# Three-slot staging of gathered token rows in the MoE stage (xg tile, arena layout behind it, gather loop on GpSimd)

A Trainium2 kernel in raw Bass, reviewed for correctness before it was run.

## The reference

~~~python
import numpy as np
import jax
import jax.numpy as jnp
def _softmax(x, axis=-1):
    return jax.nn.softmax(x, axis=axis)
def _gelu(x):
    return jax.nn.gelu(x, approximate=True)
def _silu(x):
    return jax.nn.silu(x)
def _sigmoid(x):
    return jax.nn.sigmoid(x)
def _layernorm(x, axis=-1, eps=1e-05):
    m = jnp.mean(x, axis=axis, keepdims=True)
    v = jnp.var(x, axis=axis, keepdims=True)
    return (x - m) / jnp.sqrt(v + eps)
def _scatter_add(tgt, idx, src, axis=0):
    return tgt.at[idx].add(src)
def _segment_sum(src, seg, n):
    return jax.ops.segment_sum(src, seg, n)
kernel_name = 'mk_gps_d1_gnn_r8_f167b3'
def setup_inputs(seed: int=0):
    np.random.seed(seed)
    _w = jnp.asarray
    def _rec_inputs():
        import jax
        import jax.numpy as jnp
        _gk = jax.random.key(seed)
        x = -0.0001126 + 1 * jax.random.normal(jax.random.fold_in(_gk, 1), (1250, 768), jnp.float32)
        _s = jax.random.randint(jax.random.fold_in(_gk, 2), (20000,), 0, 1250, jnp.int32)
        _d = jax.random.randint(jax.random.fold_in(_gk, 3), (20000,), 0, 1250, jnp.int32)
        _loop = jnp.arange(1250, dtype=jnp.int32)
        src = jnp.concatenate([_s, _d, _loop])
        dst = jnp.concatenate([_d, _s, _loop])
        _o = jnp.argsort(dst, stable=True)
        src = src[_o]
        dst = dst[_o]
        return (x, src, dst)
    x, src, dst = _rec_inputs()
    def _L0_gnn_setup():
        import jax, jax.numpy as jnp
        import numpy as np
        N = 1250
        E = 12500
        D = 768
        H = 1536
        EPS_MSG = 1e-07
        EPS_BN = 1e-05
        def segment_softmax(logits, seg, num_segments):
            m = jax.ops.segment_max(logits, seg, num_segments=num_segments)
            m = jnp.where(jnp.isfinite(m), m, 0.0)
            e = jnp.exp(logits - m[seg])
            s = jax.ops.segment_sum(e, seg, num_segments=num_segments)
            return e / (s[seg] + 1e-16)
        key = jax.random.key(seed)
        ks = jax.random.split(key, 8)
        x = jax.random.normal(ks[0], (N, D), dtype=jnp.float32)
        edge_index = jax.random.randint(ks[1], (2, E), 0, N, dtype=jnp.int32)
        batch = jnp.zeros((N,), dtype=jnp.int32)
        t = jnp.asarray(1.0, dtype=jnp.float32)
        s1 = 1.0 / np.sqrt(D)
        s2 = 1.0 / np.sqrt(H)
        W1 = jax.random.uniform(ks[2], (D, H), jnp.float32, -s1, s1)
        b1 = jax.random.uniform(ks[3], (H,), jnp.float32, -s1, s1)
        bn_gamma = jnp.ones((H,), jnp.float32)
        bn_beta = jnp.zeros((H,), jnp.float32)
        bn_mean = jnp.zeros((H,), jnp.float32)
        bn_var = jnp.ones((H,), jnp.float32)
        W2 = jax.random.uniform(ks[4], (H, D), jnp.float32, -s2, s2)
        b2 = jax.random.uniform(ks[5], (D,), jnp.float32, -s2, s2)
        return {'x': x, 'edge_index': edge_index, 'batch': batch, 't': t, 'W1': W1, 'b1': b1, 'bn_gamma': bn_gamma, 'bn_beta': bn_beta, 'bn_mean': bn_mean, 'bn_var': bn_var, 'W2': W2, 'b2': b2}
    _L0_gnn_all = _L0_gnn_setup()
    _L0_gnn_in = {k: v for k, v in _L0_gnn_all.items() if k in ('t', 'W1', 'b1', 'bn_gamma', 'bn_beta', 'bn_mean', 'bn_var', 'W2', 'b2')}
    del _L0_gnn_all
    def _L0_mix_setup():
        import jax, jax.numpy as jnp
        import numpy as np
        DIM = 768
        HEADS = 12
        DH = DIM // HEADS
        M = 256
        EPS = 0.0001
        def softmax_kernel(data, proj, is_query):
            data_normalizer = data.shape[-1] ** (-0.25)
            ratio = proj.shape[0] ** (-0.5)
            data_dash = jnp.einsum('bhsd,md->bhsm', data_normalizer * data, proj)
            diag = 0.5 * data_normalizer ** 2 * jnp.sum(data * data, axis=-1, keepdims=True)
            if is_query:
                stab = jnp.max(data_dash, axis=-1, keepdims=True)
            else:
                stab = jnp.max(data_dash, axis=(-2, -1), keepdims=True)
            stab = jax.lax.stop_gradient(stab)
            return ratio * (jnp.exp(data_dash - diag - stab) + EPS)
        key = jax.random.key(seed)
        kx, kq, kk, kv, ko, kp = jax.random.split(key, 6)
        B, S = (8, 512)
        w_scale = DIM ** (-0.5)
        return {'x': jax.random.normal(kx, (B, S, DIM), jnp.float32), 'Wq': jax.random.normal(kq, (DIM, DIM), jnp.float32) * w_scale, 'Wk': jax.random.normal(kk, (DIM, DIM), jnp.float32) * w_scale, 'Wv': jax.random.normal(kv, (DIM, DIM), jnp.float32) * w_scale, 'Wo': jax.random.normal(ko, (DIM, DIM), jnp.float32) * w_scale, 'proj': jax.random.normal(kp, (M, DH), jnp.float32)}
    _L0_mix_all = _L0_mix_setup()
    _L0_mix_in = {k: v for k, v in _L0_mix_all.items() if k in ('Wq', 'Wk', 'Wv', 'Wo', 'proj')}
    del _L0_mix_all
    def _L0_ffn_setup():
        import jax, jax.numpy as jnp
        import numpy as np
        S, B, DIM = (1024, 4, 768)
        N_EXPERTS = 8
        HID = 256
        key = jax.random.key(seed)
        ks = jax.random.split(key, 6)
        scale = 0.02
        return {'hidden_states': jax.random.normal(ks[0], (S, B, DIM), dtype=jnp.float32), 'router_w': jax.random.normal(ks[1], (DIM, N_EXPERTS), dtype=jnp.float32) * scale, 'router_b': jnp.zeros((N_EXPERTS,), dtype=jnp.float32), 'w1': jax.random.normal(ks[2], (N_EXPERTS, DIM, HID), dtype=jnp.float32) * scale, 'w2': jax.random.normal(ks[3], (N_EXPERTS, DIM, HID), dtype=jnp.float32) * scale, 'w3': jax.random.normal(ks[4], (N_EXPERTS, HID, DIM), dtype=jnp.float32) * scale}
    _L0_ffn_all = _L0_ffn_setup()
    _L0_ffn_in = {k: v for k, v in _L0_ffn_all.items() if k in ('router_w', 'router_b', 'w1', 'w2', 'w3')}
    del _L0_ffn_all
    return {'x': x, 'src': src, 'dst': dst, 'L0_gnn_t': _L0_gnn_in['t'], 'L0_gnn_W1': _L0_gnn_in['W1'], 'L0_gnn_b1': _L0_gnn_in['b1'], 'L0_gnn_bn_gamma': _L0_gnn_in['bn_gamma'], 'L0_gnn_bn_beta': _L0_gnn_in['bn_beta'], 'L0_gnn_bn_mean': _L0_gnn_in['bn_mean'], 'L0_gnn_bn_var': _L0_gnn_in['bn_var'], 'L0_gnn_W2': _L0_gnn_in['W2'], 'L0_gnn_b2': _L0_gnn_in['b2'], 'L0_mix_Wq': _L0_mix_in['Wq'], 'L0_mix_Wk': _L0_mix_in['Wk'], 'L0_mix_Wv': _L0_mix_in['Wv'], 'L0_mix_Wo': _L0_mix_in['Wo'], 'L0_mix_proj': _L0_mix_in['proj'], 'L0_ffn_router_w': _L0_ffn_in['router_w'], 'L0_ffn_router_b': _L0_ffn_in['router_b'], 'L0_ffn_w1': _L0_ffn_in['w1'], 'L0_ffn_w2': _L0_ffn_in['w2'], 'L0_ffn_w3': _L0_ffn_in['w3']}
def reference(x, src, dst, L0_gnn_t, L0_gnn_W1, L0_gnn_b1, L0_gnn_bn_gamma, L0_gnn_bn_beta, L0_gnn_bn_mean, L0_gnn_bn_var, L0_gnn_W2, L0_gnn_b2, L0_mix_Wq, L0_mix_Wk, L0_mix_Wv, L0_mix_Wo, L0_mix_proj, L0_ffn_router_w, L0_ffn_router_b, L0_ffn_w1, L0_ffn_w2, L0_ffn_w3):
    import jax
    import jax.numpy as jnp
    def _L0_gnn_ref(x, edge_index, batch, t, W1, b1, bn_gamma, bn_beta, bn_mean, bn_var, W2, b2):
        import jax, jax.numpy as jnp
        import numpy as np
        N = 1250
        E = 12500
        D = 768
        H = 1536
        EPS_MSG = 1e-07
        EPS_BN = 1e-05
        def segment_softmax(logits, seg, num_segments):
            m = jax.ops.segment_max(logits, seg, num_segments=num_segments)
            m = jnp.where(jnp.isfinite(m), m, 0.0)
            e = jnp.exp(logits - m[seg])
            s = jax.ops.segment_sum(e, seg, num_segments=num_segments)
            return e / (s[seg] + 1e-16)
        src, dst = (edge_index[0], edge_index[1])
        msg = jax.nn.relu(x[src]) + EPS_MSG
        alpha = segment_softmax(msg * t, dst, N)
        agg = jax.ops.segment_sum(msg * alpha, dst, num_segments=N)
        out = agg + x
        z = out @ W1 + b1
        z = (z - bn_mean) * jax.lax.rsqrt(bn_var + EPS_BN) * bn_gamma + bn_beta
        z = jax.nn.relu(z)
        z = z @ W2 + b2
        return x + z
    def _L0_mix_ref(x, Wq, Wk, Wv, Wo, proj):
        import jax, jax.numpy as jnp
        import numpy as np
        DIM = 768
        HEADS = 12
        DH = DIM // HEADS
        M = 256
        EPS = 0.0001
        def softmax_kernel(data, proj, is_query):
            data_normalizer = data.shape[-1] ** (-0.25)
            ratio = proj.shape[0] ** (-0.5)
            data_dash = jnp.einsum('bhsd,md->bhsm', data_normalizer * data, proj)
            diag = 0.5 * data_normalizer ** 2 * jnp.sum(data * data, axis=-1, keepdims=True)
            if is_query:
                stab = jnp.max(data_dash, axis=-1, keepdims=True)
            else:
                stab = jnp.max(data_dash, axis=(-2, -1), keepdims=True)
            stab = jax.lax.stop_gradient(stab)
            return ratio * (jnp.exp(data_dash - diag - stab) + EPS)
        B, S, _ = x.shape
        def split_heads(t):
            return t.reshape(B, S, HEADS, DH).transpose(0, 2, 1, 3)
        q = split_heads(x @ Wq)
        k = split_heads(x @ Wk)
        v = split_heads(x @ Wv)
        qp = softmax_kernel(q, proj, is_query=True)
        kp = softmax_kernel(k, proj, is_query=False)
        k_sum = jnp.sum(kp, axis=2)
        d_inv = 1.0 / jnp.einsum('bhsm,bhm->bhs', qp, k_sum)
        ctx = jnp.einsum('bhsm,bhsd->bhmd', kp, v)
        out = jnp.einsum('bhsm,bhmd,bhs->bhsd', qp, ctx, d_inv)
        out = out.transpose(0, 2, 1, 3).reshape(B, S, DIM)
        return out @ Wo
    def _L0_ffn_ref(hidden_states, router_w, router_b, w1, w2, w3):
        import jax, jax.numpy as jnp
        import numpy as np
        S, B, DIM = (1024, 4, 768)
        N_EXPERTS = 8
        HID = 256
        s, b, h = hidden_states.shape
        route = jax.nn.softmax(hidden_states @ router_w + router_b, axis=2)
        max_prob = jnp.max(route, axis=2).reshape(-1, 1)
        max_ind = jnp.argmax(route, axis=2).reshape(-1)
        x = hidden_states.reshape(-1, h)
        out = jnp.zeros_like(x)
        for e in range(N_EXPERTS):
            mask = (max_ind == e)[:, None]
            xe = jnp.where(mask, x, 0.0)
            oe = jax.nn.silu(xe @ w1[e]) * (xe @ w2[e]) @ w3[e]
            out = out + jnp.where(mask, oe, 0.0)
        out = out.astype(jnp.bfloat16) * max_prob
        return out.reshape(s, b, h)
    edge_index = jnp.stack([src, dst])
    batch0 = jnp.zeros((1250,), jnp.int32)
    xn = _layernorm(x, axis=-1)
    x = x + _L0_gnn_ref(xn, edge_index, batch0, L0_gnn_t, L0_gnn_W1, L0_gnn_b1, L0_gnn_bn_gamma, L0_gnn_bn_beta, L0_gnn_bn_mean, L0_gnn_bn_var, L0_gnn_W2, L0_gnn_b2) + _L0_mix_ref(xn[None], L0_mix_Wq, L0_mix_Wk, L0_mix_Wv, L0_mix_Wo, L0_mix_proj)[0]
    x = x + _L0_ffn_ref(_layernorm(x, axis=-1)[None], L0_ffn_router_w, L0_ffn_router_b, L0_ffn_w1, L0_ffn_w2, L0_ffn_w3)[0]
    return x
_drawn_inputs = setup_inputs
def setup_inputs(seed=0):
    import zlib
    import numpy as np
    out = dict(_drawn_inputs(seed))
    spreads = {'L0_gnn_bn_gamma': (1.0, 0.2),
     'L0_gnn_bn_beta': (0.0, 0.41),
     'L0_gnn_bn_mean': (0.0, 0.382),
     'L0_gnn_bn_var': (1.0, 0.6),
     'L0_ffn_router_b': (0.0, 0.8)}
    factors = {'L0_gnn_b1': 8.0,
     'L0_gnn_b2': 7.981,
     'L0_mix_Wq': 8.0,
     'L0_mix_Wk': 8.0,
     'L0_mix_Wv': 3.879,
     'L0_mix_Wo': 4.174,
     'L0_mix_proj': 8.0,
     'L0_ffn_router_w': 8.0,
     'L0_ffn_w1': 8.0,
     'L0_ffn_w2': 8.0,
     'L0_ffn_w3': 8.0}
    for name, (base, spread) in spreads.items():
        noise = np.random.default_rng([zlib.crc32(name.encode()), seed]).standard_normal(out[name].shape)
        drawn = base * np.exp(spread * noise) if base else spread * noise
        out[name] = jnp.asarray(drawn.astype(out[name].dtype))
    for name, factor in factors.items():
        out[name] = (out[name] * factor).astype(out[name].dtype)
    return out
~~~

## The kernel before

This version passed the check below.

Parts that the change does not touch are left out, as marked.

~~~python
import concourse.bass as bass
from concourse import mybir
from contextlib import ExitStack
F32, F32R = mybir.dt.float32, mybir.dt.float32r
BF16, FP16, I32 = mybir.dt.bfloat16, mybir.dt.float16, mybir.dt.int32
ALU = mybir.AluOpType
ACT = mybir.ActivationFunctionType
X_AXIS = mybir.AxisListType.X
class Chain:
    def __init__(self, eng, sem):
        self.eng, self.sem, self.start, self.n = eng, sem, 0, 0
    def at(self, start):
        self.start, self.n = start, 0
    def __call__(self, ins):
        self.n += 1
        ins.then_inc(self.sem, 1)
        self.eng.wait_ge(self.sem, self.start + self.n)
def build(nc, x, src, dst, t, W1, b1, gamma, beta, mean, var, W2, b2, Wq, Wk, Wv, Wo, proj,
          router_w, router_b, w1, w2, w3, out):
    N, D = x.shape
    P = 125
    BLK = N // P
    PAIRS = BLK // 2
    K = D // 128
    M, DH = proj.shape
    HEADS = D // DH
    HP = HEADS // 2
    RATIO = M ** -0.5
    NORM = DH ** -0.25
    EPS = 1e-4
    BANKS = [(0, 512), (512, 1024), (1024, N)]
    E = src.shape[0]
    ET = 324
    GT = 4
    EG = ET // GT
    ER, PADV = ET // 3, 5000
    HID = W1.shape[1]
    HC = HID // 128
    HALF = D // 2
    NE, _, FH = w1.shape
    FC = FH // 128
    SB = 17
    SLOTS = SB * 128
    SHIFT = 60.0
# ... lines 45 to 47 left out
    with ctx:
        def sem(name):
            return ctx.enter_context(nc.semaphore(name))
        def sems(name, n):
            return [sem(f"{name}{i}") for i in range(n)]
        ARENA = 212800
        arena = ctx.enter_context(nc.sbuf_tensor("arena", [128, ARENA], mybir.dt.uint8))
# ... lines 55 to 72 left out
        O_X = 15360
        O_T = O_X + 60032
        O_V = O_T + 30720
        O_C = O_V + 33024
        O_W = O_C + 60064
# ... lines 78 to 123 left out
        logit = const("logit", [128, BLK, NE], F32)
        prob = const("prob", [128, BLK], F32)
        best = const("best", [128, BLK], F32)
        pos = const("pos", [128, BLK], F32)
        quo = const("quo", [128, BLK], F32)
        k128 = const("k128", [128, SB], F32)
        upto = const("upto", [128, SB], F32)
        down = const("down", [128, NE], F32)
        nblk = const("nblk", [128, NE], F32)
        endb = const("endb", [128, NE], F32)
        tokid = const("tokid", [128, BLK], F32)
        idxy = const("idxy", [128, BLK], I32)
        tok = const("tok", [128, SB], I32)
        expf = const("expf", [1, SB], F32)
        expi = const("expi", [1, SB], I32)
        r_x = Region(O_X, O_T)
        XTh = r_x("XTh", [128, K, N], F32R)
        XTl = r_x("XTl", [128, K, N], F32R)
        attT = at("attT", [128, K, N], F32, O_T)
        r_c = Region(O_C, O_W)
        xin = r_c("xin", [128, BLK, D], F32)
        xn = at("xn", [128, BLK, D], F32, O_T)
        praw = r_c("praw", [128, 2, 128], F32)
        pscaled = r_c("pscaled", [128, 2 * M], F32)
        edi = r_c("edi", [128, 2, 3, 128], I32)
        edf = r_c("edf", [128, 2, 3, 128], F32)
        emask = r_c("emask", [16, 2, ET], F32)
        r_v = Region(O_V, O_C)
        wraw = r_v("wraw", [128, 3, K, 128], F32)
        wh = r_v("wh", [128, 3, K, 128], F32R)
        wl = r_v("wl", [128, 3, K, 128], F32R)
        V = r_v("V", [128, BLK, 2, DH + 1], F32)
        r_c = Region(O_C, O_W)
        KTh = r_c("KTh", [128, N], F32R)
        KTl = r_c("KTl", [128, N], F32R)
        QTh = r_c("QTh", [128, N], F32R)
        QTl = r_c("QTl", [128, N], F32R)
        VT = r_c("VT", [128, N], F32)
        sq = r_c("sq", [128, N], F32)
        kp = r_c("kp", [128, 2, BLK, M], F32)
        ctxT = r_c("ctxT", [128, 2 * M], F32)
        att = r_c("att", [128, BLK, 128], F32)
        r_w = Region(O_W, ARENA)
        qe = r_w("qe", [128, 2, 2, M], F32)
        qpT = r_w("qpT", [128, 2, 2, 2, P], F32)
        ctxs = r_w("ctxs", [128, 2, 2, DH + 1], F32)
        projh = r_w("projh", [128, 2 * M], F32R)
        projl = r_w("projl", [128, 2 * M], F32R)
        CT = at("CT", [128, BLK, N], F32R, O_C)
        crow = at("crow", [128, 2, N], F32, O_C + 50016)
        r_w = Region(O_W, ARENA)
        ohs = r_w("ohs", [128, GT, N], BF16)
        ohd = r_w("ohd", [128, GT, P], BF16)
        dist = r_w("dist", [128, GT, P], BF16)
        r_v = Region(O_V, O_V + 3 * 9216)
        r_c = Region(O_C, O_C + 50016)
        woh = [r_v("woh0", [128, K, HALF], F32R), r_c("woh1", [128, K, HALF], F32R)]
        wol = [r_v("wol0", [128, K, HALF], F32R), r_c("wol1", [128, K, HALF], F32R)]
        woraw = r_v("woraw", [128, K, HALF], F32)
        atth = r_c("atth", [128, 2, K, P], F32R)
        attl = r_c("attl", [128, 2, K, P], F32R)
        rtile = r_c("rtile", [128, 2, HALF], F32)
        b2row = r_c("b2row", [128, D], F32)
        r_t = Region(O_T, O_C)
        parts = [[r_t(f"{n}{u}", [128, BLK, 128], F32R) for n in ("Eh", "El", "Mh", "Ml")] for u in range(2)]
        Ef = r_t("Ef", [128, BLK, 128], F32)
        msg = r_t("msg", [128, 2, BLK, 128], F32)
        w1raw = r_t("w1raw", [128, 2, K, 128], F32)
        r_w = Region(O_W, ARENA)
        rec = r_w("rec", [128, N], F32)
        agg = r_w("agg", [128, N], F32)
        r_t = Region(O_T, O_T + 12288)
        w1h = r_t("w1h", [128, 2, K, 128], F32R)
        w1l = r_t("w1l", [128, 2, K, 128], F32R)
        HT = at("HT", [128, HC, N], F32, O_C)
        w2h = [at("w2h0", [128, HC, HALF], F32R, O_T + 12288), at("w2h1", [128, HC, HALF], F32R, O_X)]
        w2l = [at("w2l0", [128, HC, HALF], F32R, O_T + 30720), at("w2l1", [128, HC, HALF], F32R, O_X + 18432)]
        hth = [at("hth0", [128, HC, P], F32R, O_T + 49152), at("hth1", [128, HC, P], F32R, O_X + 36864)]
        htl = [at("htl0", [128, HC, P], F32R, O_T + 55168), at("htl1", [128, HC, P], F32R, O_X + 42880)]
        w2raw = at("w2raw", [128, 2, 3, HALF], F32, O_W)
        rtile2 = at("rtile2", [128, 2, HALF], F32, O_W + 9216)
        x1 = at("x1", [128, BLK, D], F32, O_T + 12288)
        xn2 = at("xn2", [128, 2, D], F32, O_T + 43008)
        r_x = Region(O_X + 49152, O_T)
        xn2T = r_x("xn2T", [128, 2, K, P], F32)
        stats2 = r_x("stats2", [128, BLK, 12], F32)
        mv2 = r_x("mv2", [128, BLK, 2], F32)
        sd2 = r_x("sd2", [128, BLK], F32)
        cmpk = r_x("cmpk", [128, BLK, 16], F32)
        cmpe = r_x("cmpe", [128, NE, BLK], F32)
        cmpb = r_x("cmpb", [1, SB, NE], F32)
        sume = r_x("sume", [128, BLK, NE], F32)
        qtok = r_x("qtok", [128, BLK, SB], F32)
        onehot = r_x("onehot", [128, BLK, NE], F32)
        carry = r_x("carry", [128, BLK + 1, NE], F32)
        w12raw = [at("w12raw0", [128, K, 2 * FH], F32, O_X), None]
        w3raw = [at("w3raw0", [128, FC, D], F32, O_X + 12288), None]
        w12h = [at("w12h0", [128, K, 2 * FH], F32R, O_X + 18432), None]
        w12l = [at("w12l0", [128, K, 2 * FH], F32R, O_X + 30720), None]
        w3h = [at("w3h0", [128, FC, D], F32R, O_X + 43008), None]
        w3l = [at("w3l0", [128, FC, D], F32R, O_T), None]
        r_f = Region(O_T + 49152, ARENA)
        w12raw[1] = r_f("w12raw1", [128, K, 2 * FH], F32)
        w3raw[1] = r_f("w3raw1", [128, FC, D], F32)
        w12h[1] = r_f("w12h1", [128, K, 2 * FH], F32R)
        w12l[1] = r_f("w12l1", [128, K, 2 * FH], F32R)
        w3h[1] = r_f("w3h1", [128, FC, D], F32R)
        w3l[1] = r_f("w3l1", [128, FC, D], F32R)
        xg = r_f("xg", [128, 2, D], F32)
        rhot = at("rhot", [128, BLK, 128], F32, O_T + 49152 + 55296)
        xgh = r_f("xgh", [128, 2, K, 128], F32R)
        xgl = r_f("xgl", [128, 2, K, 128], F32R)
        gate = r_f("gate", [128, FH], F32)
        hid = r_f("hid", [128, FH], F32)
        hidh = r_f("hidh", [128, FC, 128], F32R)
        hidl = r_f("hidl", [128, FC, 128], F32R)
        yb = r_f("yb", [128, 2, D], BF16)
        yg = at("yg", [128, BLK, D], BF16, O_T + 49152)
        PS = ctx.enter_context(nc.psum_tensor("PS", [128, 4096], F32))
        PA = PS[:, 0:1536]
        PB = PS[:, 1536:3072]
        KBANK = (6, 7, 3, 4)
        def bank(i):
            return PS[:, 512 * i:512 * (i + 1)]
        res_d = nc.dram_tensor("res_scratch", (N, D), F32).ap()
        def blocks(ap):
            return ap.rearrange("(b p) d -> p b d", p=P)
        x_b, res_b = blocks(x), blocks(res_d)
        xn2_d = nc.dram_tensor("xn2_scratch", (N, D), F32).ap()
        y_d = nc.dram_tensor("expert_out_scratch", (SLOTS, D), BF16).ap()
        def cols_by_k(w):
            return w.rearrange("(k p) n -> p k n", p=128)
        s_x = sems("s_x", PAIRS)
        s_cst = sem("s_cst")
        s_par = sem("s_par")
        s_pre = sem("s_pre")
        EDGE_COLS, BN_ROWS, EDGE_ROWS, LIMITS, PROJ_T, MAX_T, STAB = range(1, 8)
        s_prd = sem("s_prd")
        EDGE_F, EDGE_COL_D, EDGE_MM, EDGE_EL, BN_D, LIM_I, PROJ_D, GMAX_D, MROW_D, STAB_D = 1, 3, 5, 6, 7, 8, 9, 10, 11, 12
        s_var = sem("s_var")
        s_sd = sem("s_sd")
        s_xn = sem("s_xn")
        s_xt = sem("s_xt")
        s_xth = sem("s_xth")
        s_xtl = sem("s_xtl")
        s_b2 = sem("s_b2")
        c_dve = sem("c_dve")
        c_pool = sem("c_pool")
        s_turn = sem("s_turn")
        s_wl = sem("s_wl")
        s_wsp = sem("s_wsp")
        s_w0h = sem("s_w0h")
        s_wok = sem("s_wok")
        s_kps = sem("s_kps")
        s_kh = sem("s_kh")
        s_kl = sem("s_kl")
        s_vps = sem("s_vps")
        s_vt = sem("s_vt")
        s_qps = sem("s_qps")
        s_qh = sem("s_qh")
        s_ql = sem("s_ql")
        s_kd = sem("s_kd")
        s_kdc = sem("s_kdc")
        s_kdg = sem("s_kdg")
        s_ksum = sem("s_ksum")
        s_kmT = sem("s_kmT")
        s_dg = sem("s_dg")
        s_stb = sem("s_stb")
        s_kb = sem("s_kb")
        s_ke = sem("s_ke")
        s_stc = sem("s_stc")
        s_kf = sem("s_kf")
        s_vtp = sem("s_vtp")
        s_v = sem("s_v")
        s_cx = sem("s_cx")
        s_cxs = sem("s_cxs")
        s_qdg = sem("s_qdg")
        s_qd = sem("s_qd")
        s_qb = sem("s_qb")
        s_qe = sem("s_qe")
        s_qt = sem("s_qt")
        s_qp = sem("s_qp")
        s_o = sem("s_o")
        s_at = sem("s_at")
        s_aT = sem("s_aT")
        s_as = sem("s_as")
        s_out = sem("s_out")
        s_pad = sem("s_pad")
        s_e = sem("s_e")
        s_bnv = sem("s_bnv")
        s_oh = sem("s_oh")
        s_od = sem("s_od")
        s_ab = sem("s_ab")
        s_ohf = sem("s_ohf")
        s_cn = sem("s_cn")
        s_cr = sem("s_cr")
        s_ct = sem("s_ct")
        s_cs = sem("s_cs")
        s_wor = sem("s_wor")
        s_woh = sem("s_woh")
        s_wol = sem("s_wol")
        s_ath = sem("s_ath")
        s_atl = sem("s_atl")
        s_ow = sem("s_ow")
# ... lines 328 to 367 left out
        SHIFTED, ONE_HOT, EXPERTS, SLOTS_D = range(1, 5)
# ... lines 369 to 377 left out
        s_g = sems("s_g", 2)
        s_gt = sem("s_gt")
        s_gh = sem("s_gh")
        s_gl = sem("s_gl")
# ... lines 382 to 397 left out
        def _(sp):
# ... lines 399 to 456 left out
            def store_norm2(b):
                sp.wait_ge(s_xn2, b + 1)
                sp.dma_start(blocks(xn2_d)[:, b], xn2[0:P, b % 2]).then_inc(s_xn2s[b % 2], 16)
            residual(0, res_b, rtile2, s_r2l, s_r2s)
            for n in range(2 * BLK):
# ... lines 462 to 466 left out
                elif n + 1 < 2 * BLK:
                    sp.wait_ge(s_r2, n)
                    sp.dma_start(rtile2[0:P, (n + 1) % 2], res_b[:, b + 1, HALF:D]).then_inc(s_r2l[(n + 1) % 2], 16)
                if n >= BLK + 2:
                    store_norm2(n - BLK - 2)
                if h == 0:
                    sp.wait_ge(s_r2, n + 1)
                    sp.dma_start(res_b[:, b, 0:HALF], rtile2[0:P, n % 2]).then_inc(s_r2s[n % 2], 16)
                if n == BLK:
                    for i in range(2):
                        sp.wait_ge(s_r2s[i], 16 * (BLK // 2))
                    sp.wait_ge(s_o2, BLK)
                    sp.dma_start(x1[0:P, :, 0:HALF], res_b[:, :, 0:HALF]).then_inc(s_x1l, 16)
            for b in range(BLK - 2, BLK):
                store_norm2(b)
            sp.wait_ge(s_route, EXPERTS)
            def load_expert(n, u, again=True):
                e = nc.sync.value_load(expi[0:1, bass.ds(n, 1)], min_val=0, max_val=NE - 1)
                if again:
                    sp.wait_ge(s_fl, n - 1)
                sp.dma_start(w12raw[u][:, :, 0:FH], w1[bass.ds(e, 1)].rearrange("a (k p) h -> p (a k) h", p=128)).then_inc(s_fr[u], 16)
                sp.dma_start(w12raw[u][:, :, FH:2 * FH], w2[bass.ds(e, 1)].rearrange("a (k p) h -> p (a k) h", p=128)).then_inc(s_fr[u], 16)
                if again:
                    sp.wait_ge(s_f3, n - 1)
                sp.dma_start(w3raw[u][:], w3[bass.ds(e, 1)].rearrange("a (k p) h -> p (a k) h", p=128)).then_inc(s_f3r[u], 16)
            for u in range(2):
                load_expert(u, u, again=False)
            with sp.Fori(1, SB // 2) as i:
                for u in range(2):
                    load_expert(i * 2 + u, u)
            load_expert(SB - 1, 0)
            for b in range(BLK):
                sp.wait_ge(s_fin, b + 1)
                sp.dma_start(blocks(out)[0:112, b], x1[0:112, b]).then_inc(s_out, 16)
                sp.dma_start(blocks(out)[112:P, b], x1[112:P, b]).then_inc(s_out, 16)
            sp.wait_ge(s_out, 32 * BLK)
        @block.gpsimd
        def _(pool):
            chain = Chain(pool, c_pool)
            nc.gpsimd.memset(ident[:], 0.0).then_inc(c_pool, 1)
            nc.gpsimd.memset(ones[:], 1.0).then_inc(c_pool, 1)
            nc.gpsimd.iota(minus[:], [[-1, N]], base=0, channel_multiplier=0, allow_small_or_imprecise_dtypes=True).then_inc(s_cst, 1)
            nc.gpsimd.iota(gidx[:], [[1, EG], [0, GT]], base=0, channel_multiplier=0, allow_small_or_imprecise_dtypes=True).then_inc(s_cst, 1)
            nc.gpsimd.iota(blo[:], [[0, 1]], base=0, channel_multiplier=P, allow_small_or_imprecise_dtypes=True).then_inc(s_cst, 1)
            nc.gpsimd.memset(zeros[:], 0.0).then_inc(s_cst, 1)
            nc.gpsimd.iota(k128[:], [[128, SB]], base=0, channel_multiplier=0, allow_small_or_imprecise_dtypes=True).then_inc(s_cst, 1)
            nc.gpsimd.iota(upto[:], [[1, SB]], base=0, channel_multiplier=0, allow_small_or_imprecise_dtypes=True).then_inc(s_cst, 1)
            nc.gpsimd.iota(down[:], [[-1, NE]], base=NE, channel_multiplier=0, allow_small_or_imprecise_dtypes=True).then_inc(s_cst, 1)
            nc.gpsimd.iota(tokid[:], [[P, BLK]], base=0, channel_multiplier=1, allow_small_or_imprecise_dtypes=True).then_inc(s_cst, 1)
            nc.gpsimd.memset(eps5[:], 1e-5).then_inc(s_cst, 1)
            nc.gpsimd.memset(vsum[:, :, DH:DH + 1], RATIO * EPS * BLK).then_inc(s_cst, 1)
            pool.wait_ge(c_pool, 2)
            nc.gpsimd.affine_select(out=ident[:], in_=ident[:], compare_op=ALU.not_equal, fill=1.0, base=0,
                                    pattern=[[-1, 128]], channel_multiplier=1).then_inc(s_cst, 1)
            nc.gpsimd.affine_select(out=tri[:], in_=ones[:], compare_op=ALU.is_gt, fill=0.0, base=0,
                                    pattern=[[1, 128]], channel_multiplier=-1).then_inc(s_cst, 1)
            pool.sem_inc(s_wsp, 1)
            pool.wait_ge(s_wok, 1)
            pool.sem_inc(s_wsp, 1)
            with pool.Fori(1, HP) as j:
                pool.wait_ge(s_wl, 48 * j + 48)
                pool.wait_ge(s_qps, 3 * j)
                pool.sem_inc(s_turn, 1)
                chain.at(1 + j)
                chain(nc.gpsimd.tensor_copy(wh[:], wraw[:]))
                nc.gpsimd.tensor_tensor(wl[:], wraw[:], wh[:].bitcast(F32), ALU.subtract).then_inc(s_wok, 1)
                pool.wait_ge(s_wok, j + 1)
                pool.sem_inc(s_wsp, 1)
            pool.wait_ge(s_wor, 16)
            nc.gpsimd.tensor_copy(woh[0][:], woraw[:]).then_inc(s_woh, 1)
            pool.wait_ge(s_woh, 1)
            nc.gpsimd.tensor_tensor(wol[0][:], woraw[:], woh[0][:].bitcast(F32), ALU.subtract).then_inc(s_wol, 1)
            def messages(c):
                u = c % 2
                pool.wait_ge(s_ml[u], 16 * (c // 2 + 1))
                for b in range(BLK):
                    ins = nc.gpsimd.tensor_scalar(msg[0:P, u, b, :], msg[0:P, u, b, :], rstd[0:P, b:b + 1], shift[0:P, b:b + 1], ALU.mult, ALU.add)
                chain(ins)
                nc.gpsimd.tensor_scalar(msg[0:P, u], msg[0:P, u], 0.0, None, ALU.max).then_inc(s_ms, 1)
            chain.at(1 + HP)
            messages(0)
            messages(1)
            for c in range(K):
                u = c % 2
                if c >= 2:
                    messages(c)
                pool.wait_ge(s_eh, c + 1)
                nc.gpsimd.tensor_tensor(parts[u][1][0:P], Ef[0:P], parts[u][0][0:P].bitcast(F32), ALU.subtract)
                pool.wait_ge(s_mh, c + 1)
                nc.gpsimd.tensor_tensor(parts[u][3][0:P], msg[0:P, u], parts[u][2][0:P].bitcast(F32), ALU.subtract).then_inc(s_ep, 1)
            for i in range(2):
                pool.wait_ge(s_xn2s[i], 16 * PAIRS)
            pool.wait_ge(s_tok, 1)
            def gather(n):
                if n < SB:
                    if n >= 2:
                        pool.wait_ge(s_gt, n - 1)
                    nc.gpsimd.indirect_dma_start(out=xg[:, n % 2, :], out_offset=None, in_=xn2_d,
                                                 in_offset=bass.IndirectOffsetOnAxis(ap=tok[:, n:n + 1], axis=0)).then_inc(s_g[n % 2], 16)
            gather(0)
            for n in range(SB):
                u = n % 2
                gather(n + 1)
                pool.wait_ge(s_f3h, n + 1)
                nc.gpsimd.tensor_tensor(w3l[u][:], w3raw[u][:], w3h[u][:].bitcast(F32), ALU.subtract).then_inc(s_f3, 1)
            for i in range(2):
                pool.wait_ge(s_ys[i], 16 * (SB // 2 + 2 - i))
            for b in range(BLK):
                nc.gpsimd.indirect_dma_start(out=yg[0:P, b, :], out_offset=None, in_=y_d,
                                             in_offset=bass.IndirectOffsetOnAxis(ap=idxy[0:P, b:b + 1], axis=0)).then_inc(s_g[b // PAIRS], 16)
        @block.scalar
        def _(act):
            for dup in range(2):
                act.dma_start(praw[:, :, 64 * dup:64 * dup + 64], proj.rearrange("(c p) d -> p c d", p=128)).then_inc(s_par, 16)
            for i, row in enumerate((gamma, beta, mean, var, b1)):
                act.dma_start(bnr[HC * i:HC * i + HC, :], row.rearrange("(a n) -> a n", n=128)).then_inc(s_par, 16)
            act.dma_start(tb[:], t.rearrange("(a n) -> a n", a=1).to_broadcast([128, 1])).then_inc(s_par, 16)
            act.wait_ge(s_cst, 16)
            def deviation(h):
                act.wait_ge(s_var, PAIRS * (h + 1))
                nc.scalar.activation(stdev[0:P, PAIRS * h:PAIRS * (h + 1)], meanvar[0:P, PAIRS * h:PAIRS * (h + 1), 1],
                                     ACT.Sqrt, bias=eps5[0:P, :]).then_inc(s_sd, 1)
            deviation(0)
            for b in range(BLK):
                if b == PAIRS:
                    deviation(1)
                    act.wait_ge(s_pre, BN_ROWS)
                    nc.scalar.activation(bns[:, 0, :], bank(7)[:, 3 * HC:4 * HC], ACT.Sqrt, bias=eps5[:]).then_inc(s_bnv, 1)
                for i in range(2):
                    act.wait_ge(s_xt, 2 * b + i + 1)
                    nc.scalar.activation(XTh[:, 3 * i:3 * i + 3, P * b:P * b + P],
                                         bank(2 * (b % 2) + i)[:, 0:375].rearrange("p (k n) -> p k n", k=3),
                                         ACT.Copy).then_inc(s_xth, 1)
                if b == 6:
                    act.wait_ge(s_wl, 48)
                    nc.scalar.activation(wh[:], wraw[:], ACT.Copy).then_inc(s_w0h, 1)
            act.wait_ge(s_prd, LIM_I)
            turns = turn_limits(nc.scalar)
            offsets = turn_offsets(nc.scalar)
            def norm2(b):
                act.wait_ge(s_v2, b + 1)
                nc.scalar.activation(sd2[0:P, b:b + 1], mv2[0:P, b, 1:2], ACT.Sqrt, bias=eps5[0:P, :]).then_inc(s_sd2, 1)
            def put_norm2(b):
                act.wait_ge(s_x2t, b + 1)
                if b >= 2:
                    act.wait_ge(s_lg, b - 1)
                for c in range(2):
                    ins = nc.scalar.activation(xn2T[:, b % 2, 3 * c:3 * c + 3], bank((2, 5)[b % 2] + c)[:, 0:375].rearrange("p (k n) -> p k n", k=3),
                                               ACT.Copy)
                ins.then_inc(s_x2s, 1)
            with act.Fori(0, HP) as j:
                act.wait_ge(s_vps, 3 * j + 3)
                nc.scalar.activation(VT[:], PA[:, 0:N], ACT.Copy).then_inc(s_vt, 1)
                for n, (c0, c1) in enumerate(BANKS):
                    act.wait_ge(s_kps, 3 * j + n + 1)
                    nc.scalar.activation(KTh[:, c0:c1], PB[:, c0:c1], ACT.Copy)
                    nc.scalar.activation(sq[:, c0:c1], PB[:, c0:c1], ACT.Square).then_inc(s_kh, 1)
                for b in range(BLK):
                    act.wait_ge(s_kb, BLK * j + b + 1)
                    for a in range(2):
                        ins = nc.scalar.activation(kp[0:P, a, b, :], bank(KBANK[b % 4])[0:P, M * a:M * a + M], ACT.Exp,
                                                   bias=kneg[0:P, b, a:a + 1])
                    ins.then_inc(s_ke, 1)
                act.wait_ge(s_kdg, j + 1)
                for n, (c0, c1) in enumerate(BANKS):
                    act.wait_ge(s_qps, 3 * j + n + 1)
                    nc.scalar.activation(QTh[:, c0:c1], PB[:, c0:c1], ACT.Copy)
                    nc.scalar.activation(sq[:, c0:c1], PB[:, c0:c1], ACT.Square).then_inc(s_qh, 1)
                    if n == 1:
                        act.wait_ge(s_stc, j + 1)
                        for a in range(2):
                            ins = nc.scalar.activation(kfac[0:P, :, a], kexp[0:P, :, a], ACT.Exp, bias=nstab[0:P, a:a + 1])
                        ins.then_inc(s_kf, 1)
                def put_attT(b):
                    act.wait_ge(s_aT, BLK * j + b + 1)
                    nc.scalar.activation(attT[:, bass.ds(j, 1), P * b:P * b + P],
                                         bank(4 + b % 2)[:, 0:P].rearrange("p (a n) -> p a n", a=1),
                                         ACT.Copy).then_inc(s_as, 1)
                for u in range(BLK):
                    act.wait_ge(s_qb, BLK * j + u + 1)
                    if u >= 2:
                        act.wait_ge(s_qt, BLK * j + u - 1)
                    for a in range(2):
                        ins = nc.scalar.activation(qe[0:P, u % 2, a, :], bank(6 + u % 2)[0:P, M * a:M * a + M],
                                                   ACT.Exp, bias=qbias[0:P, u % 2, a:a + 1])
                    ins.then_inc(s_qe, 1)
                    if u == 2:
                        act.wait_ge(s_cx, 2 * j + 1)
                        nc.scalar.activation(ctxT[0:DH + 1, :], bank(3)[0:DH + 1, :], ACT.Copy).then_inc(s_cxs, 1)
                    if u == 3:
                        act.wait_ge(s_cx, 2 * j + 2)
                        nc.scalar.activation(ctxs[:], bank(3)[:, 0:260].rearrange("p (a c d) -> p a c d", a=2, c=2),
                                             ACT.Copy).then_inc(s_cxs, 1)
# ... lines 660 to 780 left out
            def rows_parts(n, u):
                act.wait_ge(s_gt, n + 1)
                act.wait_ge(s_up, n + 1)
                for c in range(2):
# ... lines 785 to 831 left out
        def _(dve):
# ... lines 833 to 840 left out
            def edge_columns():
                dve.wait_ge(s_pre, EDGE_COLS)
                nc.vector.tensor_scalar(dneg[:], bank(4)[:, 0:ET], -1.0, None, ALU.mult).then_inc(s_prd, 1)
                nc.vector.tensor_scalar(sneg[:], bank(5)[:, 0:ET], -1.0, None, ALU.mult).then_inc(s_prd, 1)
                nc.vector.tensor_reduce(tmm[0:ER, 0, :], edf[0:ER, 0], X_AXIS, ALU.min).then_inc(s_prd, 1)
                nc.vector.tensor_reduce(tmm[0:ER, 1, :], edf[0:ER, 0], X_AXIS, ALU.max).then_inc(s_prd, 1)
            def edge_ranges():
                dve.wait_ge(s_pre, EDGE_ROWS)
                chain(nc.vector.tensor_scalar(emask[0:BLK, 0], bank(5)[0:BLK, 0:ET], blo[0:BLK], None, ALU.is_ge))
                chain(nc.vector.tensor_scalar(emask[0:BLK, 1], bank(4)[0:BLK, 0:ET], blo[0:BLK], float(P), ALU.subtract, ALU.is_lt))
                chain(nc.vector.tensor_tensor(emask[0:BLK, 0], emask[0:BLK, 0], emask[0:BLK, 1], ALU.mult))
# ... lines 852 to 857 left out
                chain(nc.vector.reduce_max(emax[0:BLK, 1:2], emask[0:BLK, 1], X_AXIS))
                chain(nc.vector.tensor_scalar(elim[0:BLK, 1:2], emax[0:BLK, 0:1], 1.0, None, ALU.max))
                chain(nc.vector.tensor_scalar(elim[0:BLK, 0:1], emax[0:BLK, 1:2], -1.0, float(EG), ALU.mult, ALU.add))
                chain(nc.vector.tensor_scalar(elim[0:BLK, 2:3], elim[0:BLK, 1:2], -1.0, None, ALU.add))
                chain(nc.vector.tensor_tensor(elim[0:BLK, 0:1], elim[0:BLK, 0:1], elim[0:BLK, 2:3], ALU.min))
                nc.vector.tensor_tensor(elim[0:BLK, 2:3], elim[0:BLK, 1:2], elim[0:BLK, 0:1], ALU.subtract).then_inc(s_prd, 1)
# ... lines 864 to 886 left out
            for h in range(2):
# ... lines 888 to 895 left out
                if h == 1:
                    nc.vector.tensor_scalar(twice[0:P], rstd[0:P], 1.0, None, ALU.add)
                    chain(nc.vector.scalar_tensor_tensor(out=shift[0:P], in0=meanvar[0:P, :, 0], scalar=-1.0, in1=rstd[0:P],
                                                         op0=ALU.mult, op1=ALU.mult))
                for b in range(PAIRS * h, PAIRS * (h + 1)):
                    normalise(b)
                    if b >= 1:
                        low_parts(b - 1)
                    {0: edges_to_float, 2: edge_columns, 4: edge_ranges, 6: batch_norm, 7: edge_limits}.get(b, lambda: None)()
            low_parts(BLK - 1)
            dve.wait_ge(s_w0h, 1)
# ... lines 907 to 909 left out
            for a in range(2):
                chain(nc.vector.tensor_scalar(pscaled[64 * a:64 * a + 64, M * a:M * a + M], bank(6)[64 * a:64 * a + 64, 0:M],
                                              NORM, None, ALU.mult))
            chain(nc.vector.tensor_copy(projh[:], pscaled[:]))
            nc.vector.tensor_tensor(projl[:], pscaled[:], projh[:].bitcast(F32), ALU.subtract).then_inc(s_prd, 1)
            dve.wait_ge(s_prd, PROJ_D)
            nc.vector.reduce_max(gmax[:], XTh[:].bitcast(F32).rearrange("p k n -> p (k n)"), X_AXIS).then_inc(s_prd, 1)
            def route():
# ... lines 918 to 920 left out
                nc.vector.tensor_copy(sume[0:P], logit[0:P]).then_inc(s_route, 1)
                chain(nc.vector.tensor_scalar(logit[0:P], logit[0:P], 0.0, None, ALU.is_equal))
                chain(nc.vector.tensor_tensor(logit[0:P], logit[0:P], down[0:P].unsqueeze(1).to_broadcast(grid), ALU.mult))
                chain(nc.vector.reduce_max(best[0:P], logit[0:P], X_AXIS))
# ... lines 925 to 940 left out
                chain(nc.vector.reduce_sum(expf[:], cmpb[:], X_AXIS))
                chain(nc.vector.tensor_scalar(expf[:], expf[:], float(NE - 1), None, ALU.min))
                nc.vector.tensor_copy(expi[:], expf[:]).then_inc(s_route, 1)
                chain(nc.vector.tensor_tensor(nblk[0:P], endb[0:P], nblk[0:P], ALU.subtract))
                chain(nc.vector.tensor_scalar(nblk[0:P], nblk[0:P], 128.0, None, ALU.mult))
                chain(nc.vector.tensor_tensor(sume[0:P], bank(5)[0:P, 0:BLK * NE].rearrange("p (b e) -> p b e", b=BLK), carry[0:P, 0:BLK], ALU.add))
                chain(nc.vector.tensor_tensor(sume[0:P], sume[0:P], nblk[0:P].unsqueeze(1).to_broadcast(grid), ALU.add))
# ... lines 948 to 972 left out
            PER = 6 + 3 * BLK
            with dve.Fori(0, HP) as j:
# ... lines 975 to 981 left out
                for u in range(BLK):
                    dve.wait_ge(s_kd, BLK * j + u + 1)
                    chain(nc.vector.reduce_max(kmax[0:P, u], bank(KBANK[u % 4])[0:P, :].rearrange("p (a m) -> p a m", a=2), X_AXIS))
                    nc.vector.tensor_scalar(kneg[0:P, u], kmax[0:P, u], -1.0, None, ALU.mult).then_inc(s_kb, 1)
                chain(nc.vector.reduce_max(km[0:P], kmax[0:P].rearrange("p b a -> p a b"), X_AXIS))
                nc.vector.sem_inc(s_ksum, 1)
# ... lines 988 to 992 left out
                chain(nc.vector.reduce_sum(vsum[0:P, :, 0:DH], PA[0:P, 0:1280].rearrange("p (b a d) -> p a d b", b=BLK, a=2), X_AXIS))
                chain(nc.vector.tensor_scalar(vsum[0:P, :, 0:DH], vsum[0:P, :, 0:DH], RATIO * EPS, None, ALU.mult))
                low_bank(QTl, QTh, s_qh, s_ql, 0)
                dve.wait_ge(s_kmT, j + 1)
                chain(nc.vector.reduce_max(gmx[0:2, :], bank(6)[0:2, 0:P], X_AXIS))
                nc.vector.tensor_scalar(dg[0:2, :], ident[0:2, 0:2], gmx[0:2, :], None, ALU.mult).then_inc(s_dg, 1)
                low_bank(QTl, QTh, s_qh, s_ql, 1)
                dve.wait_ge(s_stb, j + 1)
                nc.vector.tensor_scalar(nstab[0:P, :], bank(7)[0:P, 0:2], -1.0, None, ALU.mult).then_inc(s_stc, 1)
                low_bank(QTl, QTh, s_qh, s_ql, 2)
                dve.wait_ge(s_kf, j + 1)
                for b0, b1 in ((0, 8), (8, BLK)):
                    nc.vector.scalar_tensor_tensor(out=V[0:P, b0:b1, :, 0:DH],
                                                   in0=PA[0:P, 128 * b0:128 * b1].rearrange("p (b a d) -> p b a d", b=b1 - b0, a=2),
                                                   scalar=RATIO, in1=kfac[0:P, b0:b1].unsqueeze(3).to_broadcast([P, b1 - b0, 2, DH]),
                                                   op0=ALU.mult, op1=ALU.mult)
                nc.vector.tensor_scalar(V[0:P, :, :, DH], kfac[0:P], RATIO, None, ALU.mult).then_inc(s_v, 1)
                dve.wait_ge(s_qdg, j + 1)
                chain(nc.vector.tensor_copy(qdiag[0:P], bank(5)[0:P, 256:276].rearrange("p (b a) -> p b a", a=2)))
# ... lines 1012 to 1071 left out
            for b in range(BLK):
                if b in (3, 6):
                    exponentials(b // 6)
                with dve.Fori(turns[b], turns[b + 1]) as n:
                    g = nc.s_assert_within(n + offsets[b], 0, EG - 1, skip_runtime_bounds_check_because="turns map to groups first .. end - 1 of the block, all within the list")
                    for u in range(GT):
                        dve.wait_ge(s_ohf, n * GT + u + 1)
                        if u % 2:
                            nc.vector.tensor_scalar(ohd[:, u, :], minus[:, P * b:P * b + P], dneg[:, bass.ds(g * GT + u, 1)], None, ALU.is_equal)
                        nc.vector.tensor_scalar(ohs[:, u, :], minus[:], sneg[:, bass.ds(g * GT + u, 1)], None, ALU.is_equal).then_inc(s_oh, 1)
            for c in range(K):
                if c >= 1:
                    exponentials(c + 1)
                dve.wait_ge(s_sum, 2 * c + 1)
                chain(nc.vector.tensor_scalar(rec[:], PS[:, 0:N], 1e-37, None, ALU.max))
                nc.vector.sem_inc(s_sumr, 1)
                chain(nc.vector.reciprocal(rec[:], rec[:]))
# ... lines 1089 to 1187 left out
        def _(pe):
# ... lines 1189 to 1471 left out
            def turn_rows(n, u, i):
                pe.wait_ge(s_g[u], i * 16 + 16)
                pe.wait_ge(s_gl, n + 1)
                for k in range(K):
                    ins = nc.tensor.transpose(bank(k // 3)[:, 128 * (k % 3):128 * (k % 3) + 128], xg[:, u, 128 * k:128 * k + 128], ident[:])
                ins.then_inc(s_gt, 1)
            def up(n, u):
                pe.wait_ge(s_gl, n + 2)
# ... lines 1480 to 1523 left out
_INS = ['x', 'src', 'dst', 'L0_gnn_t', 'L0_gnn_W1', 'L0_gnn_b1', 'L0_gnn_bn_gamma', 'L0_gnn_bn_beta', 'L0_gnn_bn_mean',
        'L0_gnn_bn_var', 'L0_gnn_W2', 'L0_gnn_b2', 'L0_mix_Wq', 'L0_mix_Wk', 'L0_mix_Wv', 'L0_mix_Wo', 'L0_mix_proj',
        'L0_ffn_router_w', 'L0_ffn_router_b', 'L0_ffn_w1', 'L0_ffn_w2', 'L0_ffn_w3']
def kernel(**inputs):
# ... lines 1528 to 1533 left out
    for name in _INS:
# ... lines 1535 to 1538 left out
        args.append(nc.dram_tensor(f"in_{name}_dram", a.shape, _mybir.dt.from_np(a.dtype), kind="ExternalInput").ap())
    out = nc.dram_tensor("out_0_dram", (1250, 768), _mybir.dt.float32, kind="ExternalOutput").ap()
# ... lines 1541 to 1544 left out
~~~

## The change

The expert stage gathers 128 token rows per slot block from `xn2_d` into `xg`, and TensorE transposes them from there. The change deepens `xg` from two slots to three through a constant `XG`. The gather for block n then waits only for the transposes of block n - 3 rather than n - 2. GpSimd should stall less on `s_gt`, and the row gathers can run further ahead of TensorE.

~~~diff
--- before.py
+++ after.py
@@ -215,8 +215,9 @@
         sume = r_x("sume", [128, BLK, NE], F32)
         qtok = r_x("qtok", [128, BLK, SB], F32)
         onehot = r_x("onehot", [128, BLK, NE], F32)
         carry = r_x("carry", [128, BLK + 1, NE], F32)
+        XG = 3
         w12raw = [at("w12raw0", [128, K, 2 * FH], F32, O_X), None]
         w3raw = [at("w3raw0", [128, FC, D], F32, O_X + 12288), None]
         w12h = [at("w12h0", [128, K, 2 * FH], F32R, O_X + 18432), None]
         w12l = [at("w12l0", [128, K, 2 * FH], F32R, O_X + 30720), None]
@@ -228,9 +229,9 @@
         w12h[1] = r_f("w12h1", [128, K, 2 * FH], F32R)
         w12l[1] = r_f("w12l1", [128, K, 2 * FH], F32R)
         w3h[1] = r_f("w3h1", [128, FC, D], F32R)
         w3l[1] = r_f("w3l1", [128, FC, D], F32R)
-        xg = r_f("xg", [128, 2, D], F32)
+        xg = r_f("xg", [128, XG, D], F32)
         rhot = at("rhot", [128, BLK, 128], F32, O_T + 49152 + 55296)
         xgh = r_f("xgh", [128, 2, K, 128], F32R)
         xgl = r_f("xgl", [128, 2, K, 128], F32R)
         gate = r_f("gate", [128, FH], F32)
@@ -558,11 +559,11 @@
                 pool.wait_ge(s_xn2s[i], 16 * PAIRS)
             pool.wait_ge(s_tok, 1)
             def gather(n):
                 if n < SB:
-                    if n >= 2:
-                        pool.wait_ge(s_gt, n - 1)
-                    nc.gpsimd.indirect_dma_start(out=xg[:, n % 2, :], out_offset=None, in_=xn2_d,
+                    if n >= XG:
+                        pool.wait_ge(s_gt, n - XG + 1)
+                    nc.gpsimd.indirect_dma_start(out=xg[:, n % XG, :], out_offset=None, in_=xn2_d,
                                                  in_offset=bass.IndirectOffsetOnAxis(ap=tok[:, n:n + 1], axis=0)).then_inc(s_g[n % 2], 16)
             gather(0)
             for n in range(SB):
                 u = n % 2
~~~

## The check

The check is the build for the chip, then a run in the instruction-level simulator with its race detector on. The run must end, and the outputs must be finite and agree with the reference within bounds. The ways it can end:

A. it passes
B. a data race: two accesses to the same memory (SBUF, PSUM or DRAM) that nothing orders, a PSUM bank conflict among them
C. a semaphore race: a wait that different increments can meet, or an increment or clear that is not ordered with a wait and can change what the wait sees
D. deadlock or hang: instructions wait on each other for ever, whether the build finds the cycle, the simulator stops, or the run times out
E. NaN or inf turns up in an output or on the way
F. wrong values: finite, but they differ from the reference by more than the check allows
G. a read of memory that was never written or still holds another tile's data, or an access out of bounds
H. the build refuses the kernel: no space, an operand or instruction that the hardware rules do not allow, or a check of the builder such as low-precision accumulation
I. the chip stops the program with an error

## The review, before the run

**Least trusted place: producer and consumer of `xg`.** The writer is `gather`, now `out=xg[:, n % XG, :]`, behind `pool.wait_ge(s_gt, n - XG + 1)`. The reader is `turn_rows(n, u, i)`, which the diff does not touch. It reads `xg[:, u, 128 * k:128 * k + 128]` with the same `u` that indexes the two-element list in `pe.wait_ge(s_g[u], i * 16 + 16)`. So `u` is n % 2.

| n | gather writes slot | transposes read slot |
|---|---|---|
| 0 | 0 | 0 |
| 1 | 1 | 1 |
| 2 | 2 | 0 |
| 3 | 0 | 1 |
| 4 | 1 | 0 |

From n = 2 on, the reader is in the wrong slot, and slot 2 is never read.

**Ordering on slot 0.** `gather(3)` writes slot 0 once `s_gt >= 1`, which means only that the transposes of block 0 have ended. `turn_rows(2)` reads slot 0 after `s_g[0] >= 32` and `s_gl >= 3`. `gather(3)` increments `s_g[1]`, which TensorE next waits for at 32 in `turn_rows(3)`, after the read. In the other direction, `gather(3)` is issued after `s_f3h >= 2`, and nothing shown makes that imply `s_gt >= 3`. The DMA write and the TensorE read therefore touch the same bytes with no order between them.

`gather(4)` into slot 1 (`s_gt >= 2`) against `turn_rows(3)` reading slot 1 is the same case. It repeats in later blocks. In the old code, `gather(n)` waited for `s_gt >= n - 1`, which covered the previous reader of its slot.

**Values.** Without a detector, block 2 would transpose rows of block 0 or block 3, or a mixture. Tokens would get other tokens' expert outputs. This is finite but wrong, and comes behind the race.

**Semaphores `s_g`.** They still alternate by `n % 2`. `gather(2)` now has no `s_gt` wait, so `gather(0)` and `gather(2)` may both be in flight on `s_g[0]`. The wait `s_g[0] >= 16` in `turn_rows(0)` could then be met by a mixture of their increments. The Trainium skill's DMA page asks for one semaphore per in-flight slot for this reason.

Whether this is open depends on `s_f3h`: GpSimd issues `gather(2)` only after `s_f3h >= 1` and the first `w3l` subtraction. If the `w3h` cast of block 0 follows a wait on `s_gt`, the order holds; if it runs ahead, it does not. That cast is not shown. This is the main rival, and it would occur one trip earlier than the slot clash.

**Totals.** Each gather still gives 16, with nine on `s_g[0]` and eight on `s_g[1]`. The final `yg` gathers start from the same counts. No wait became stronger, so no new hang.

**Space.**
- `r_f` starts at 124544 and `xg` at 179840. `xg` grows from 6144 to 9216 bytes.
- The last tile, `yb`, ends at 208512, below `ARENA` = 212800.
- `rhot` (5120 bytes at 179840) still lies inside slots 0 and 1, and gathers start after `s_tok`.
- Slot 2 (185984 to 189056) holds old `HT` bytes; the `s_xn2s` waits come after that stage.
- `yb` now overlaps `rtile2` (from 208416) by 96 bytes. The residual loads end before the `xn2` rows are gathered, so that is ordered.
- `xgl`, `gate` and `hid` now overlap `w2raw`, which earlier stages have already consumed.

**Other points.** Shapes and dtypes are unchanged; the `[128, D]` fp32 destination is legal. Slots 0 and 1 are written before any read, so no NaN is expected. The out-of-range guard `if n < SB` is unchanged.

Chances: A 1%, B 58%, C 23%, D 1%, E 1%, F 13%, G 2%, H 1%, I 0%.

Forecast: B.

## The result

The version failed with a semaphore race.

~~~text
SemaphoreRace: PE (I-8783) waits for semaphore $233 s_g0 >= 16, which can be met by Pool (I-764) (incremented it to 16) and also by Pool (I-772) (incremented it to 32): on hardware the wait may pass after either.
~~~

## The repair

A later version passed the same check. Against the failing version:

~~~diff
--- before.py
+++ after.py
@@ -210,33 +210,32 @@
         mv2 = r_x("mv2", [128, BLK, 2], F32)
         sd2 = r_x("sd2", [128, BLK], F32)
         cmpk = r_x("cmpk", [128, BLK, 16], F32)
         cmpe = r_x("cmpe", [128, NE, BLK], F32)
         cmpb = r_x("cmpb", [1, SB, NE], F32)
         sume = r_x("sume", [128, BLK, NE], F32)
         qtok = r_x("qtok", [128, BLK, SB], F32)
         onehot = r_x("onehot", [128, BLK, NE], F32)
         carry = r_x("carry", [128, BLK + 1, NE], F32)
-        XG = 3
         w12raw = [at("w12raw0", [128, K, 2 * FH], F32, O_X), None]
         w3raw = [at("w3raw0", [128, FC, D], F32, O_X + 12288), None]
         w12h = [at("w12h0", [128, K, 2 * FH], F32R, O_X + 18432), None]
         w12l = [at("w12l0", [128, K, 2 * FH], F32R, O_X + 30720), None]
         w3h = [at("w3h0", [128, FC, D], F32R, O_X + 43008), None]
         w3l = [at("w3l0", [128, FC, D], F32R, O_T), None]
         r_f = Region(O_T + 49152, ARENA)
         w12raw[1] = r_f("w12raw1", [128, K, 2 * FH], F32)
         w3raw[1] = r_f("w3raw1", [128, FC, D], F32)
         w12h[1] = r_f("w12h1", [128, K, 2 * FH], F32R)
         w12l[1] = r_f("w12l1", [128, K, 2 * FH], F32R)
         w3h[1] = r_f("w3h1", [128, FC, D], F32R)
         w3l[1] = r_f("w3l1", [128, FC, D], F32R)
-        xg = r_f("xg", [128, XG, D], F32)
+        xg = r_f("xg", [128, 2, D], F32)
         rhot = at("rhot", [128, BLK, 128], F32, O_T + 49152 + 55296)
         xgh = r_f("xgh", [128, 2, K, 128], F32R)
         xgl = r_f("xgl", [128, 2, K, 128], F32R)
         gate = r_f("gate", [128, FH], F32)
         hid = r_f("hid", [128, FH], F32)
         hidh = r_f("hidh", [128, FC, 128], F32R)
         hidl = r_f("hidl", [128, FC, 128], F32R)
         yb = r_f("yb", [128, 2, D], BF16)
         yg = at("yg", [128, BLK, D], BF16, O_T + 49152)
@@ -554,26 +553,27 @@
                 pool.wait_ge(s_eh, c + 1)
                 nc.gpsimd.tensor_tensor(parts[u][1][0:P], Ef[0:P], parts[u][0][0:P].bitcast(F32), ALU.subtract)
                 pool.wait_ge(s_mh, c + 1)
                 nc.gpsimd.tensor_tensor(parts[u][3][0:P], msg[0:P, u], parts[u][2][0:P].bitcast(F32), ALU.subtract).then_inc(s_ep, 1)
             for i in range(2):
                 pool.wait_ge(s_xn2s[i], 16 * PAIRS)
             pool.wait_ge(s_tok, 1)
             def gather(n):
                 if n < SB:
-                    if n >= XG:
-                        pool.wait_ge(s_gt, n - XG + 1)
-                    nc.gpsimd.indirect_dma_start(out=xg[:, n % XG, :], out_offset=None, in_=xn2_d,
+                    if n >= 2:
+                        pool.wait_ge(s_gt, n - 1)
+                    nc.gpsimd.indirect_dma_start(out=xg[:, n % 2, :], out_offset=None, in_=xn2_d,
                                                  in_offset=bass.IndirectOffsetOnAxis(ap=tok[:, n:n + 1], axis=0)).then_inc(s_g[n % 2], 16)
             gather(0)
+            gather(1)
             for n in range(SB):
                 u = n % 2
-                gather(n + 1)
+                gather(n + 2)
                 pool.wait_ge(s_f3h, n + 1)
                 nc.gpsimd.tensor_tensor(w3l[u][:], w3raw[u][:], w3h[u][:].bitcast(F32), ALU.subtract).then_inc(s_f3, 1)
             for i in range(2):
                 pool.wait_ge(s_ys[i], 16 * (SB // 2 + 2 - i))
             for b in range(BLK):
                 nc.gpsimd.indirect_dma_start(out=yg[0:P, b, :], out_offset=None, in_=y_d,
                                              in_offset=bass.IndirectOffsetOnAxis(ap=idxy[0:P, b:b + 1], axis=0)).then_inc(s_g[b // PAIRS], 16)
         @block.scalar
         def _(act):
~~~

## Which parts matter

Each of these was run through the same check:

- only the part of the repair at lines 233 to 233 (from `xg = r_f("xg", [128, XG, D], F32)`) of the failing version: was refused by the build ("IndexError: index 2 for dimension 1 is out of range [0, 2) for [128, 2, 768]. Note bass does not support negative indexing. /   line 1542, in kernel: build(nc, *args, out) /   line 504, in build: @block.gpsimd")
- only the part of the repair at lines 563 to 570 (from `if n >= XG:`) of the failing version: passed the check

## Why

**The fault.** The change made the guard of a gather depend on the slot count, but left the semaphore list at two. The lines are `if n >= XG:` with `pool.wait_ge(s_gt, n - XG + 1)`, against `.then_inc(s_g[n % 2], 16)`.

The guard on `s_gt` did two jobs in the earlier version. It kept `gather(n)` from writing a slot still being read. It also kept `gather(n)` from incrementing `s_g[n % 2]` while TensorE could still be waiting for block n - 2 on that same semaphore. For the second job, `gather(n)` needs `s_gt >= n - 1`, because `s_gt` rises once per block, after that block's transposes.

| gather | semaphore raised to | `s_gt` needed | `s_gt` waited for after the change |
|---|---|---|---|
| 0 | `s_g[0]` = 16 | none | none |
| 1 | `s_g[1]` = 16 | none | none |
| 2 | `s_g[0]` = 32 | 1 | none |
| 3 | `s_g[1]` = 32 | 2 | 1 |
| 4 | `s_g[0]` = 48 | 3 | 2 |

From n = 2 on, the wait is one block short.

**How the message arises.** By count, the first increment of `s_g[0]` is `gather(0)` and the second is `gather(2)`. These match the two Pool increments, to 16 and to 32. The PE wait `s_g0 >= 16` matches `pe.wait_ge(s_g[u], i * 16 + 16)` with u = 0 and i = 0.

On GpSimd, `gather(0)` and `gather(1)` come first. After `pool.wait_ge(s_f3h, n + 1)` with n = 0 and one subtraction, `gather(2)` is issued. None of these steps showed the checker that TensorE had passed its wait for block 0. Either increment could meet the wait.

**The repair.** The part at lines 563 to 570 passed alone, so it holds the cure. Inside it, `if n >= 2:` and `pool.wait_ge(s_gt, n - 1)` remove the reported race. `gather(2)` now comes after the transposes of block 0, and so after the wait for 16. This is a real order, not a silenced check.

The same part restores `xg[:, n % 2, :]`. That cures a second fault which no run reached. The reader takes `xg[:, u, ...]` with the `u` that indexes the two-element `s_g`, so slot 2 was written and never read. Restoring only the wait and keeping `n % XG` would leave that fault (not run).

`gather(1)` before the loop and `gather(n + 2)` inside it together place the gathers from n = 2 on one trip earlier. The version before the change passed without them, so they are not needed against this fault.

The size of `xg` is not the cause. Lines 563 to 570 passed with `xg` still at three slots, so the shifted tiles behind it do no harm in the check. The line 233 part alone was refused by the build, because the gather still indexed slot 2.

**Not settled.** The cast that raises `s_f3h` and the calls of `turn_rows` are left out. No run shows what would be reported once the semaphore race alone was removed. A three-deep version could use a semaphore per slot, with the reader's slot and counts changed to match, and new counts for the `yg` gathers that share `s_g` (not run).

## On a chip

Yes, harm is possible. The Trainium skill's page "DMA: Bandwidth & Descriptors" says that two DMAs in flight on one semaphore can satisfy a wait with a mixture of engine completions before the first has landed, and that stale partitions were seen this way on trn2. The code adds a second harm without any race: from block 2 on, except at blocks 6, 7, 12 and 13, where n % 3 and n % 2 agree, TensorE reads a different slot from the one its gather wrote.

## The review in hindsight

The review described this fault under "Semaphores `s_g`", with the right pair of gathers and the right PE wait. It noted that the fault would come "one trip earlier than the slot clash". It still chose B, with C at 23%.

The statement "Whether this is open depends on `s_f3h`" was right, but the review stopped there. For `gather(3)` the review accepted that nothing shown made `s_f3h` imply `s_gt`, and called the clash open. For `gather(2)` it left the same question undecided. The visible code leaned towards open: the first `load_expert` calls use `again=False`, so loading `w3raw` waits for neither `s_fl` nor `s_f3`, and nothing in it depends on a gather.

It also wrote that "`gather(3)` increments `s_g[1]`, which TensorE next waits for at 32". That holds once TensorE is at `turn_rows(2)`. But the guard gives only `s_gt >= 1`, and nothing shown rules out that TensorE is still at block 1's wait for 16, a case the review did not list. Tabulating the needed `s_gt` against the waited value for each gather would have shown the `s_gt` wait one block short at every step from n = 2, not only where the guard vanished.

The slot mismatch itself was found, and the table is right for blocks 0 to 4. "From n = 2 on" is too wide, since writer and reader agree again at blocks 6, 7, 12 and 13. It is a second fault, which the check did not reach.

## What to carry to other kernels

When a buffer is made deeper, change everything that counts its slots together: the writer's index, the reader's index, the semaphore list and the wait counts. A reuse guard may also be what keeps two DMAs on one semaphore apart, so loosening it for the data can open the semaphore. For each increment by a DMA that may be in flight together with another on its semaphore, write down which earlier wait on that semaphore, if any, must already have passed, and find the line that forces it. Use one semaphore per DMA that may be in flight, where a wait must tell them apart.
